# A change to a kernel

A Trainium2 kernel in raw Bass. Each change is traced through the code before it is run; then its result is given, and at the end why.

## The inputs

From the reference program:

~~~python
kernel_name = 'mk_adj_preln_d4_adj_r2_848ea0'
~~~

The reference program's inputs, by name, type and shape:

~~~text
x: float32 [64, 128, 384]
adj: float32 [64, 128, 128]
L0_gnn_Wq: float32 [384, 384]
L0_gnn_bq: float32 [384]
L0_gnn_Wk: float32 [384, 384]
L0_gnn_bk: float32 [384]
L0_gnn_Wv: float32 [384, 384]
L0_gnn_bv: float32 [384]
L0_gnn_beta: float32 []
L1_gnn_W_left: float32 [384, 384]
L1_gnn_b_left: float32 [384]
L1_gnn_W_self: float32 [384, 384]
L1_gnn_b_self: float32 [384]
L1_gnn_W_right: float32 [384, 384]
L1_gnn_b_right: float32 [384]
L1_gnn_gamma: float32 [384]
L1_gnn_beta: float32 [384]
L2_gnn_Wl: float32 [2, 384, 384]
L2_gnn_bl: float32 [2, 384]
L2_gnn_Ws: float32 [2, 384, 384]
L2_gnn_bs: float32 [2, 384]
L2_gnn_Wr: float32 [2, 384, 384]
L2_gnn_br: float32 [2, 384]
L2_gnn_ln_w: float32 [2, 384]
L2_gnn_ln_b: float32 [2, 384]
L3_gnn_Wq: float32 [384, 384]
L3_gnn_Wk: float32 [384, 384]
L3_gnn_Wv: float32 [384, 384]
L3_gnn_bv: float32 [384]
L3_gnn_Wo: float32 [384, 384]
L3_gnn_bo: float32 [384]
~~~

## The kernel

This version passes the check below. Parts that the changes do not touch are left out, as marked.

~~~python
from contextlib import ExitStack
import numpy as np
import concourse.bass as bass
from concourse import mybir
F32 = mybir.dt.float32
F16 = mybir.dt.float16
I32 = mybir.dt.int32
ALU = mybir.AluOpType
ACT = mybir.ActivationFunctionType
AX = mybir.AxisListType
G = 64
P = 128
D = 384
C = D // P
H = 12
HD = D // H
# ... lines 17 to 27 left out
class Turn:
    def __init__(self, eng, phase, t, values=None):
        self.eng, self.phase, self.t, self.values = eng, phase, t, values
# ... lines 31 to 39 left out
    def done(self, k=0, each=1, base=None):
        base = self.phase.base if base is None else base
# ... lines 42 to 54 left out
    def __init__(self, base=0, first=2, last=2, after=0):
        self.base, self.first, self.last, self.after = base, first, last, after
# ... lines 57 to 69 left out
class TwoLayerPhase(Phase):
# ... lines 71 to 79 left out
    def run(self, eng, step):
        for t in range(self.first):
            step(Turn(eng, self, t))
        with eng.Fori(self.first // 2 + 1, G - 1) as i:
            values = {"i": i}
            step(Turn(eng, self, (2, -1), values))
            step(Turn(eng, self, (2, 0), values))
        for t in range(self.tasks - self.last, self.tasks + self.after):
            step(Turn(eng, self, t))
def wait(eng, sem, value):
    if isinstance(value, int) and value <= 0:
        return
    eng.wait_ge(sem, value)
# ... lines 93 to 96 left out
def build(nc, ins, out):
    with ExitStack() as ctx:
        def sb(stack, name, shape, dt=F32):
            return stack.enter_context(nc.sbuf_tensor(name, shape, dt))
        semaphores = {}
        def sem(name):
            if name not in semaphores:
                semaphores[name] = ctx.enter_context(nc.semaphore(name))
            return semaphores[name]
        banks = [ctx.enter_context(nc.psum_tensor(f"bank{b}", [P, 512], F32)) for b in range(8)]
        x = sb(ctx, "x", [P, G, D])
        raw = sb(ctx, "raw_weights", [P, 6, C, D])
        raw_bias = sb(ctx, "raw_bias", [P, 10, D])
# ... lines 110 to 118 left out
        scale = sb(ctx, "weight_scale", [P, 4])
        unscale = sb(ctx, "weight_unscale", [P, 4])
        tables_ready = sem("tables_ready")
        weights_loaded = sem("weights_loaded")
# ... lines 123 to 135 stand in the diff
                self.work = [(k, c) for k in sorted(self.group_of) for c in range(C)]
                self.to_reduce = [(g, n, raw[:, k]) for g, (ms, _) in enumerate(groups) for n, k in enumerate(ms)]
                self.to_reduce += [(g, len(ms), raw_bias[:, bs[0]:bs[-1] + 1]) for g, (ms, bs) in enumerate(groups) if bs]
                self.to_load = [(raw[:, k], src.rearrange("(c p) n -> p c n", p=P)) for k, src in enumerate(matrices)]
                self.to_load += [(raw_bias[:, k] if src.shape[-1] > 1 else raw_bias[:, k, 0:1], src.partition_broadcast(P))
                                 for k, src in enumerate(biases)]
                self.begun = False
            def load(self, sp, number=None):
                for dst, src in self.to_load[:number]:
                    sp.dma_start(dst, src).then_inc(weights_loaded, 16)
                    weights_asked[0] += 16
                del self.to_load[:number]
                self.all_loaded = weights_asked[0]
            def link(self, dve, ins_):
                self.count["chain"] += 1
                ins_.then_inc(w_chain, 1)
                dve.wait_ge(w_chain, self.count["chain"])
            def largest(self, dve, number=None):
# ... lines 154 to 156 left out
                    dve.wait_ge(weights_loaded, self.all_loaded)
                last = None
                for g, n, src in self.to_reduce[:number]:
                    last = dve.tensor_reduce(amax[:, g, n:n + 1], src, AX.XY, ALU.max, apply_absolute_value=True)
# ... lines 161 to 178 stand in the diff
                dve.wait_ge(w_all_max, self.n_prepared + 1)
                self.link(dve, dve.tensor_scalar(pow2[:, :].bitcast(I32), gall[:, :].bitcast(I32), EXPONENT, None,
                                                 ALU.bitwise_and))
                self.link(dve, dve.tensor_scalar(pow2[:, :], pow2[:, :], 2.0 ** -60, None, ALU.max))
                self.link(dve, dve.reciprocal(scale[:, :], pow2[:, :]))
                dve.tensor_scalar(scale[:, :], scale[:, :], TOP, None, ALU.mult)
                dve.tensor_scalar(unscale[:, :], pow2[:, :], 1.0 / TOP, None, ALU.mult).then_inc(w_scaled, 1)
                dve.wait_ge(w_scaled, self.n_prepared + 1)
            def find_largest_of_all(self, pool):
                pool.wait_ge(w_reduced, self.n_prepared + 1)
                pool.partition_all_reduce(gall[:, :], gmax[:, :], P, bass.bass_isa.ReduceOp.max).then_inc(w_all_max, 1)
            def _source(self, n, k, c):
                return banks[n % 6][:, 0:D] if self.transposed else raw[:, k, c]
            def split_low(self, dve):
                for n, (k, c) in enumerate(self.work):
                    dve.wait_ge(w_hi_ready, self.n_split + n + 1)
                    g = self.group_of[k]
                    dve.scalar_tensor_tensor(out=self.w_lo[:, k, c], in0=self._source(n, k, c), scalar=scale[:, g:g + 1],
                                             in1=self.w_hi[:, k, c], op0=ALU.mult, op1=ALU.subtract).then_inc(w_lo_ready, 1)
            def split_high(self, act):
                act.wait_ge(w_scaled, self.n_prepared + 1)
                for n, (k, c) in enumerate(self.work):
# ... lines 201 to 203 left out
                    act.activation(self.w_hi[:, k, c], self._source(n, k, c), ACT.Copy,
                                   scale=scale[:, g:g + 1]).then_inc(w_hi_ready, 1)
            def turn(self, pe):
                pe.wait_ge(weights_loaded, self.all_loaded)
                for n, (k, c) in enumerate(self.work):
                    if n >= 6:
                        pe.wait_ge(w_lo_ready, self.n_split + n - 5)
                    for e in range(C):
                        mm = pe.transpose(banks[n % 6][:, c128(e)], raw[:, k, e, c128(c)], ident[:, :])
                    mm.then_inc(w_turned, 1)
            def bias_rows_high(self, act, rows, parts):
                act.wait_ge(w_scaled, self.n_prepared + 1)
                for n, biases, g in parts:
                    act.activation(rows[:, n:n + len(biases)], raw_bias[:, biases[0]:biases[-1] + 1], ACT.Copy,
                                   scale=scale[:, g:g + 1]).then_inc(w_bias, 1)
                    self.count["bias"] += 1
            def bias_rows_low(self, dve, rows, parts):
                dve.wait_ge(w_bias, self.bias_before + len(parts))
                for n, biases, g in parts:
                    low = rows[32:33, n:n + len(biases)]
                    dve.scalar_tensor_tensor(out=low, in0=raw_bias[32:33, biases[0]:biases[-1] + 1],
                                             scalar=scale[32:33, g:g + 1], in1=low, op0=ALU.mult,
                                             op1=ALU.subtract).then_inc(w_kept, 1)
        def make_tables(pool):
            made = sem("tables_made")
# ... lines 229 to 237 left out
            pool.affine_select(out=ident[:, :], in_=ident[:, :], compare_op=ALU.not_equal, fill=1.0,
                               base=0, pattern=[[-1, P]], channel_multiplier=1)
            pool.affine_select(out=beside[:, 0, :], in_=beside[:, 0, :], compare_op=ALU.is_gt, fill=0.0,
                               base=0, pattern=[[-1, P]], channel_multiplier=1)
            pool.affine_select(out=beside[:, 1, :], in_=beside[:, 1, :], compare_op=ALU.is_gt, fill=0.0,
                               base=0, pattern=[[1, P]], channel_multiplier=-1).then_inc(tables_ready, 1)
        def attention(tag, weights, last_layer, next_weights, extras, bias_rows=None, v_bias=None, minus_beta=None, out_bias=None):
            w_hi, w_lo = weights.w_hi, weights.w_lo
            with ExitStack() as s:
# ... lines 247 to 251 left out
                bias = sb(s, f"{tag}_minus_score_bias", [P, 2, P])
# ... lines 253 to 305 left out
                phase = Phase(G, first=4, after=2) if last_layer else Phase(0, last=4, after=2)
                def hTs(n_, k, c):
                    return hT[0][:, n_.slot(k), c128(c)], hT[1][:, n_.slot(k), c128(c)]
                with nc.Block() as block:
                    @block.sync
                    def _(sp):
# ... lines 312 to 319 left out
                        def write(n_, k):
                            before, ready = n_.done(k - 1, 16, base=0), n_.done(k, base=0)
                            wait_apart(sp, (out_written, before), (result_ready, ready))
                            sp.dma_start(out[n_.graph(k)], result[:, n_.slot(k), :]).then_inc(out_written, 16)
                        def step(n_):
# ... lines 325 to 335 left out
                            if next_weights and isinstance(n_.t, int) and n_.t < 2:
                                weights.ready(sp)
# ... lines 338 to 340 left out
                        phase.run(sp, step)
# ... lines 342 to 344 left out
                    def _(pool):
# ... lines 346 to 350 left out
                        def norm(n_, k):
# ... lines 352 to 355 left out
                            pool.tensor_tensor(ln[:, 1:2], ve[:, 1:2], ln[:, 0:1], ALU.mult).then_inc(ln_ready, 1)
                        def add_to_x(n_, k):
                            wait(pool, attended_ready, n_.done(k))
                            wait(pool, x_done, n_.done(k - 1))
                            pool.tensor_tensor(xsum[:, :], attended[:, :], v_bias[:, :], ALU.add).then_inc(xsum_ready, 1)
# ... lines 361 to 363 left out
                        def add_out_bias(n_, k):
                            wait_apart(pool, (result_ready, n_.done(k - 1, base=0)))
                            pool.tensor_tensor(xsum[:, :], x[:, n_.graph(k), :], out_bias[:, :], ALU.add).then_inc(xsum_ready, 1)
                        def fold_scores(n_):
                            wait(pool, max_ready[C - 1], n_.done())
                            wait(pool, quarter_ready, n_.done(-1, base=0))
                            pool.tensor_tensor(half[:, :, :], scores[:, :, 0:P // 2], scores[:, :, P // 2:P],
                                               ALU.add).then_inc(half_ready, 1)
                            wait(pool, half_ready, n_.done(base=0))
                            wait(pool, ssum_ready, n_.done(-1, base=0))
                            pool.tensor_tensor(quarter[:, :, :], half[:, :, 0:P // 4], half[:, :, P // 4:P // 2],
                                               ALU.add).then_inc(quarter_ready, 1)
                        def step(n_):
                            if isinstance(n_.t, int) and n_.t == 0:
# ... lines 378 to 383 stand in the diff
                            if n_.has(2):
                                norm(n_, 2)
                            if last_layer and n_.has(0):
                                fold_scores(n_)
                        phase.run(pool, step)
                    @block.scalar
                    def _(act):
                        act.preload_act_table(ACT.Exp)
                        act.wait_ge(tables_ready, 1)
                        def normed(n_, k):
                            wait_apart(act, (ln_ready, n_.done(k)), (hT_psum, n_.done(k - 1)))
                            act.activation(h[:, :], x[:, n_.graph(k), :], ACT.Relu, bias=ln[:, 1:2],
                                           scale=ln[:, 0:1]).then_inc(h_ready, 1)
# ... lines 397 to 400 left out
                        def exponents(n_, k, c):
                            wait(act, max_ready[c], n_.done(k))
                            wait(act, pT_psum[c], n_.done(k - 2))
                            for i in range(HC * c, HC * c + HC):
                                last = act.activation(probs[:, n_.slot(k), i, :], scores[:, i, :], ACT.Exp,
                                                      bias=nmax[:, n_.slot(k), i:i + 1], scale=-1.0)
                            last.then_inc(probs_ready[c], 1)
                        def q_split(n_, k):
                            wait(act, q_psum, n_.done(k))
                            act.activation(qT[0][:, :], q_bank[:, 0:D], ACT.Copy, scale=q_unscale[:, 0:1]).then_inc(q_hi, 1)
                        def k_split(n_, k):
                            wait(act, k_psum, n_.done(k))
                            act.activation(kT[0][:, :], k_bank[:, 0:D], ACT.Copy, scale=unscale[:, 1:2]).then_inc(k_hi, 1)
# ... lines 414 to 422 left out
                        def o_split(n_, k):
                            wait(act, oT_psum, n_.done(k, base=0))
# ... lines 425 to 459 left out
                    def _(dve):
# ... lines 461 to 473 left out
                        def drop_masked(n_, k):
                            wait(dve, adj_loaded, n_.done(k, 16))
                            if not last_layer:
                                wait(dve, bias_ready, n_.done(k - 1))
                                dve.tensor_scalar(drop[:, :], adj_tile[:, n_.slot(k), :], 0.0, -MASKED, ALU.is_le,
                                                  ALU.mult).then_inc(drop_ready, 1)
                        def score_bias(n_, k):
                            a = adj_tile[:, n_.slot(k), :]
                            if last_layer:
                                dve.tensor_scalar(bias[:, n_.slot(k), :], a, -1.0, None, ALU.mult).then_inc(bias_ready, 1)
                            else:
                                wait(dve, drop_ready, n_.done(k))
                                dve.scalar_tensor_tensor(out=bias[:, n_.slot(k), :], in0=a, scalar=minus_beta[:, 0:1],
                                                         in1=drop[:, :], op0=ALU.mult, op1=ALU.add).then_inc(bias_ready, 1)
                        def turned_lo(n_, k):
                            wait(dve, hT_hi, n_.done(k))
                            dve.tensor_tensor(hT[1][:, n_.slot(k), :], hT_bank[:, 0:D], hT[0][:, n_.slot(k), :],
                                              ALU.subtract).then_inc(hT_lo, 1)
# ... lines 492 to 503 left out
                        def score_sums(n_, k):
                            wait(dve, quarter_ready, n_.done(k, base=0))
                            dve.tensor_reduce(ssum[:, :], quarter[:, :, :], AX.X, ALU.add).then_inc(ssum_ready, 1)
                        def nonzero_sums(n_, k):
                            wait(dve, ssum_ready, n_.done(k, base=0))
                            dve.tensor_scalar(nonzero[:, :], ssum[:, :], 0.0, None, ALU.not_equal).then_inc(nonzero_ready, 1)
                        def kept_rows(n_, k):
                            wait(dve, nonzero_ready, n_.done(k, base=0))
                            dve.scalar_tensor_tensor(out=keep[:, n_.slot(k), :], in0=nmax[:, n_.slot(k), :], scalar=0.0,
                                                     in1=nonzero[:, :], op0=ALU.not_equal, op1=ALU.max).then_inc(keep_ready, 1)
                        def q_split(n_, k):
                            wait(dve, q_hi, n_.done(k))
                            dve.scalar_tensor_tensor(out=qT[1][:, :], in0=q_bank[:, 0:D], scalar=q_unscale[:, 0:1],
                                                     in1=qT[0][:, :], op0=ALU.mult, op1=ALU.subtract).then_inc(q_lo, 1)
                        def k_split(n_, k):
                            wait(dve, k_hi, n_.done(k))
                            dve.scalar_tensor_tensor(out=kT[1][:, :], in0=k_bank[:, 0:D], scalar=unscale[:, 1:2],
                                                     in1=kT[0][:, :], op0=ALU.mult, op1=ALU.subtract).then_inc(k_lo, 1)
                        def v_split(n_, k):
                            wait(dve, v_hi, n_.done(k))
                            dve.tensor_tensor(v[1][:, n_.slot(k), :, 0:HD], v_bank[:, 0:D].rearrange("p (h e) -> p h e", h=H),
                                              v[0][:, n_.slot(k), :, 0:HD], ALU.subtract).then_inc(v_lo, 1)
                        def p_split(n_, k, c):
                            wait(dve, pT_hi[c], n_.done(k))
                            hs = slice(HC * c, HC * c + HC)
                            dve.tensor_tensor(pT[1][:, hs, :], pT_banks[c][:, :].rearrange("p (h q) -> p h q", h=HC),
                                              pT[0][:, hs, :], ALU.subtract).then_inc(pT_lo[c], 1)
# ... lines 531 to 533 left out
                        def row_scales(n_, k):
                            wait(dve, rsum_ready, n_.done(k))
                            if last_layer:
                                wait(dve, keep_ready, n_.done(k, base=0))
                                dve.scalar_tensor_tensor(out=rnorm[:, :], in0=rsum[:, :], scalar=unscale[:, 2:3],
                                                         in1=keep[:, n_.slot(k), :], op0=ALU.mult, op1=ALU.mult).then_inc(rnorm_ready, 1)
                            else:
                                dve.tensor_scalar(rnorm[:, :], rsum[:, :], unscale[:, 2:3], None, ALU.mult).then_inc(rnorm_ready, 1)
                        def attend(n_, k):
                            wait(dve, rnorm_ready, n_.done(k))
                            wait(dve, oT_psum if last_layer else xsum_ready, n_.done(k - 1, base=0))
                            dve.tensor_tensor(attended[:, :].rearrange("p (h e) -> p h e", h=H), pv[:, :, 0:HD],
                                              rnorm[:, :].unsqueeze(2).to_broadcast([P, H, HD]), ALU.mult).then_inc(attended_ready, 1)
                        def o_split(n_, k):
                            wait(dve, oT_hi, n_.done(k, base=0))
                            dve.tensor_tensor(oT[1][:, :], oT_bank[:, 0:D], oT[0][:, :], ALU.subtract).then_inc(oT_lo, 1)
                        def add_result(n_, k):
                            wait(dve, o_psum, n_.done(k, base=0))
                            wait(dve, xsum_ready, n_.done(k))
                            wait(dve, out_written, n_.done(k - 2, 16, base=0))
                            dve.scalar_tensor_tensor(out=result[:, n_.slot(k), :], in0=o_bank[:, 0:D], scalar=unscale[:, 3:4],
                                                     in1=xsum[:, :], op0=ALU.mult, op1=ALU.add).then_inc(result_ready, 1)
                        def step(n_):
                            if isinstance(n_.t, int) and n_.t == 0:
                                for k in (0, 1):
                                    stats(n_, k)
                                    mean_var(n_, k)
                                    var_eps(n_, k)
                                turned_lo(n_, 0)
                                weights.find_scales(dve)
# ... lines 564 to 572 stand in the diff
                                k_split(n_, 0)
                            if n_.has(-2):
                                row_sums(n_, -2)
                            if n_.has(1):
# ... lines 577 to 606 left out
                            if last_layer and n_.has(-1):
                                kept_rows(n_, -1)
                            if last_layer and n_.has(-2):
                                add_result(n_, -2)
                            if n_.has(-1):
                                for c in range(C):
# ... lines 613 to 621 left out
                    def _(pe):
                        pe.wait_ge(tables_ready, 1)
                        def turn_h(n_, k):
                            wait(pe, hT_lo, n_.done(k - 1))
                            if last_layer:
                                wait(pe, result_ready, n_.done(k - 4, base=0))
# ... lines 628 to 631 left out
                        def project_turned(n_, k, w, bank, ready):
# ... lines 633 to 640 left out
                            mm.then_inc(ready, 1)
                        def project_v(n_, k):
                            wait(pe, v_lo, n_.done(k - 1))
                            if last_layer:
                                wait(pe, oT_lo, n_.done(k - 2, base=0))
                            for c in range(C):
                                mm = three_products(pe, v_bank[:, 0:D], hTs(n_, k, c), (w_hi[:, 2, c], w_lo[:, 2, c]),
                                                    first=c == 0, last=c == C - 1)
                            mm.then_inc(v_psum, 1)
                        def score(n_):
                            wait_apart(pe, (q_lo, n_.done()), (k_lo, n_.done()))
                            for m in range(C):
                                for a, b in ((0, 0), (0, 1), (1, 0)):
                                    for j in range(HC):
                                        rows = slice(HD * j, HD * j + HD)
                                        mm = pe.matmul(s_banks[j][:, c128(m)], qT[a][rows, c128(m)], kT[b][rows, c128(m)],
# ... lines 657 to 663 left out
                        def attend(n_, k):
                            wait(pe, v_lo, n_.done(k))
                            for c in range(C):
# ... lines 667 to 673 left out
                        def turn_o(n_, k):
                            wait(pe, attended_ready, n_.done(k))
                            wait(pe, v_lo, n_.done(k + 1 if n_.has(k + 1) else k))
                            for c in range(C):
                                mm = pe.transpose(oT_bank[:, c128(c)], attended[:, c128(c)], ident[:, :])
                            mm.then_inc(oT_psum, 1)
                        def project_out(n_, k):
                            wait(pe, oT_lo, n_.done(k, base=0))
                            if n_.has(k + 3):
                                wait(pe, hT_lo, n_.done(k + 3))
                            for c in range(C):
                                mm = three_products(pe, o_bank[:, 0:D], (oT[0][:, c128(c)], oT[1][:, c128(c)]),
                                                    (w_hi[:, 3, c], w_lo[:, 3, c]), first=c == 0, last=c == C - 1)
                            mm.then_inc(o_psum, 1)
                        def step(n_):
# ... lines 689 to 698 stand in the diff
                                project_turned(n_, 0, 1, k_bank, k_psum)
                            if n_.has(0):
                                score(n_)
# ... lines 702 to 709 left out
                            if n_.has(0):
                                wait(pe, max_ready[C - 1], n_.done())
                            if n_.has(-1):
                                for c in range(C):
# ... lines 714 to 723 left out
                        phase.run(pe, step)
# ... lines 725 to 732 left out
        def directed(tag, phase, graph_base, weights, extras, bias_rows, tables, next_weights):
            w_hi, w_lo = weights.w_hi, weights.w_lo
            with ExitStack() as s:
# ... lines 736 to 775 left out
                with nc.Block() as block:
                    @block.sync
                    def _(sp):
                        def step(n_):
# ... lines 780 to 783 left out
                            if isinstance(n_.t, int) and 1 <= n_.t < phase.first:
                                weights.ready(sp)
                                next_weights.load(sp, None if n_.t == phase.first - 1 else 2)
                        phase.run(sp, step)
                    @block.gpsimd
                    def _(pool):
                        pool.wait_ge(tables_ready, 1)
                        def norm(n_, k):
# ... lines 792 to 795 left out
                            pool.tensor_tensor(ln[:, 1:2], ve[:, 1:2], ln[:, 0:1], ALU.mult).then_inc(d["ln_ready"], 1)
                        def ctx_norm(n_, k):
# ... lines 798 to 801 left out
                            pool.tensor_tensor(cln[:, 1:2], cve[:, 1:2], cln[:, 0:1], ALU.mult).then_inc(d["cln_ready"], 1)
                        def sides_lo(n_):
                            wait(pool, d["a_hi"], n_.done())
                            pool.tensor_tensor(sidesv[1][:, :, :], sides[:, :, :], sidesv[0][:, :, :],
                                               ALU.subtract).then_inc(d["a_lo"], 1)
                        def right_lo(n_):
                            wait(pool, d["r_hi"], n_.done())
                            pool.tensor_tensor(rightv[1][:, :], right[:, :], rightv[0][:, :], ALU.subtract).then_inc(d["r_lo"], 1)
                        def gain(n_, k):
                            wait(pool, d["o_ready"], n_.done(k))
                            wait(pool, d["tail_ready"], n_.done(k - 1))
                            pool.tensor_tensor(og[:, :], o[:, :], tables[n_.kind(k)][0], ALU.mult).then_inc(d["gained"], 1)
# ... lines 814 to 819 left out
                                    wait(pool, d["x_done"], n_.graph_done(k - 1, graph_base))
                            pool.tensor_tensor(ob[:, :], og[:, :], tables[n_.kind(k)][1], ALU.add).then_inc(d["tail_ready"], 1)
                        def step(n_):
                            if isinstance(n_.t, int) and n_.t == 0:
# ... lines 824 to 829 stand in the diff
                            if n_.has(0):
                                sides_lo(n_)
                                right_lo(n_)
                            if n_.has(-1):
# ... lines 834 to 837 left out
                        phase.run(pool, step)
                    @block.scalar
                    def _(act):
                        act.preload_act_table(ACT.Exp)
                        act.wait_ge(tables_ready, 1)
                        def normed(n_, k):
                            wait_apart(act, (d["ln_ready"], n_.graph_done(k, graph_base)), (d["hT_psum"], n_.done(k - 1)))
                            act.activation(h[:, :], x[:, n_.graph(k), :], ACT.Relu, bias=ln[:, 1:2],
                                           scale=ln[:, 0:1]).then_inc(d["h_ready"], 1)
# ... lines 847 to 849 left out
                        def exponent(n_):
                            wait(act, d["nmax_ready"], n_.done())
                            wait(act, d["den_ready"], n_.done(-1))
                            act.activation(e[:, :], u_bank[:, 0:P], ACT.Exp, bias=nmax[:, 0:1], scale=scalev,
# ... lines 854 to 861 left out
                        def weighted_own(n_):
# ... lines 863 to 865 left out
                            act.activation(own[:, :], s_bank[:, 0:D], ACT.Copy, scale=diag[:, 0:1]).then_inc(d["own_ready"], 1)
                        def norm_ctx(n_, k):
                            wait(act, d["cln_ready"], n_.done(k))
                            wait(act, d["gained"], n_.done(k - 1))
                            act.activation(o[:, :], cx[:, :], ACT.Identity, bias=cln[:, 1:2],
                                           scale=cln[:, 0:1]).then_inc(d["o_ready"], 1)
# ... lines 872 to 902 left out
                    def _(dve):
# ... lines 904 to 909 left out
                        def var_eps(n_, k):
# ... lines 911 to 913 left out
                            dve.tensor_scalar(ve[:, 1:2], mv[:, 0:1], -1.0, None, ALU.mult).then_inc(d["var_ready"], 1)
                        def turned_lo(n_, k):
                            wait(dve, d["hT_hi"], n_.done(k))
                            dve.tensor_tensor(hT[1][:, n_.slot(k), :], hT_bank[:, 0:D], hT[0][:, n_.slot(k), :],
                                              ALU.subtract).then_inc(d["hT_lo"], 1)
                        def row_max(n_):
# ... lines 920 to 922 left out
                            dve.tensor_scalar(nmax[:, :], nraw[:, :], scalev, None, ALU.mult).then_inc(d["nmax_ready"], 1)
# ... lines 924 to 932 left out
                        def denominator(n_):
                            dve.scalar_tensor_tensor(out=den[:, :], in0=zsum[:, :], scalar=1e-10, in1=tsum[:, :],
                                                     op0=ALU.mult, op1=ALU.add).then_inc(d["den_ready"], 1)
                        def scaled_denominator(n_):
                            wait(dve, d["den_ready"], n_.done())
                            g = group[n_.kind()]
                            dve.tensor_scalar(scaled_den[:, :], den[:, :], scale[:, g:g + 1], None,
                                              ALU.mult).then_inc(d["scaled_den_ready"], 1)
                        def scaled_eps(n_):
                            wait(dve, d["scaled_den_ready"], n_.done())
                            dve.scalar_tensor_tensor(out=eps[:, :], in0=scaled_den[:, :], scalar=EPS_LN, in1=scaled_den[:, :],
                                                     op0=ALU.mult, op1=ALU.mult).then_inc(d["eps_ready"], 1)
                        def part_sides(n_):
                            wait(dve, d["a_lo"], n_.done(-1))
                            wait(dve, d["eT_psum"], n_.done())
                            dve.tensor_tensor(sides[:, :, :], e_bank[:, 0:P].unsqueeze(1).to_broadcast([P, 2, P]),
                                              beside[:, :, :], ALU.mult).then_inc(d["a_sum"], 1)
                        def left_lo(n_):
                            wait(dve, d["l_hi"], n_.done())
                            dve.tensor_tensor(leftv[1][:, :], left[:, :], leftv[0][:, :], ALU.subtract).then_inc(d["l_lo"], 1)
                        def biased(n_, psum_sem, sum_sem, lo_sem, full, bank, bias):
                            wait(dve, psum_sem, n_.done())
                            wait(dve, lo_sem, n_.done(-1))
                            dve.tensor_tensor(full[:, :], bank[:, 0:D], bias, ALU.add).then_inc(sum_sem, 1)
# ... lines 957 to 967 left out
                        def context_var_eps(n_, k):
# ... lines 969 to 972 left out
                            dve.tensor_scalar(cve[:, 1:2], cmv[:, 0:1], -1.0, None, ALU.mult).then_inc(d["cvar_ready"], 1)
# ... lines 974 to 978 left out
                        def step(n_):
                            stats_ahead = n_.has(2) and n_.kind(2) != "second"
                            if isinstance(n_.t, int) and n_.t == 0:
                                for k in (0, 1):
                                    stats(n_, k)
                                    mean_var(n_, k)
# ... lines 985 to 992 stand in the diff
                                row_max(n_)
                            if n_.has(-1):
                                context_stats(n_, -1)
# ... lines 996 to 1020 left out
                            if isinstance(n_.t, int) and n_.t >= phase.tasks - phase.last:
                                next_weights.largest(dve, 1 if n_.has(0) else 2)
                        phase.run(dve, step)
                    @block.tensor
                    def _(pe):
# ... lines 1026 to 1042 left out
                        def project(n_, part, bank, ready):
# ... lines 1044 to 1053 left out
                            mm.then_inc(ready, 1)
                        def step(n_):
                            if isinstance(n_.t, int) and n_.t == 0:
                                turn_h(n_, 0)
                                weights.turn(pe)
                                weights.ready(pe)
# ... lines 1060 to 1078 left out
                        phase.run(pe, step)
        def names(prefix, *rest):
            return [ins[f"{prefix}_gnn_{r}"] for r in rest]
        W0 = Weights(names("L0", "Wq", "Wk", "Wv"), names("L0", "bq", "bk", "bv", "beta"),
# ... lines 1083 to 1088 left out
        W3 = Weights(names("L3", "Wq", "Wk", "Wv", "Wo"), names("L3", "bv", "bo"), [([k], []) for k in range(4)], True)
        with ExitStack() as s:
            w_hi, w_lo = (sb(s, f"L0_w_{a}", [P, 3, C, D], F16) for a in ("hi", "lo"))
            bias_rows = sb(s, "L0_bias_rows", [P, 2, D], F16)
# ... lines 1093 to 1105 stand in the diff
        for tag, phase, base, weights, next_weights, kinds in (
                ("L1", Phase(0, first=4, last=6, after=2), 0, W1, W2, ("only",)),
                ("L2", TwoLayerPhase(G, first=3, last=3, after=2), G, W2, W3, ("first", "second"))):
            with ExitStack() as s:
                w_hi, w_lo = (sb(s, f"{tag}_w_{a}", [P, 3 * len(kinds), C, D], F16) for a in ("hi", "lo"))
                bias_rows = sb(s, f"{tag}_bias_rows", [P, len(kinds), D], F16)
                kept_rows = sb(s, f"{tag}_gain_offset_biases", [P, len(kinds), 4, D])
# ... lines 1113 to 1139 stand in the diff
                    mm = three_products(pe, banks[6][:, 0:D], (bvT16[0][:, c, :], bvT16[1][:, c, :]),
# ... lines 1141 to 1155 stand in the diff
        "L2_gnn_ln_w", "L2_gnn_ln_b", "L3_gnn_Wq", "L3_gnn_Wk", "L3_gnn_Wv", "L3_gnn_bv", "L3_gnn_Wo", "L3_gnn_bo"]
def kernel(**inputs):
    import concourse.bacc as bacc
    from concourse.bass_utils import run_bass_kernel_spmd
# ... lines 1160 to 1171 left out
~~~

## The check

Each version is built for the chip and then run in the instruction-level simulator with its race detector on. The run must end, and the outputs must be finite and agree with the reference within bounds. A version can fail by a data race, a semaphore race, a deadlock, NaN or inf, wrong values, a read of memory that it has not written, or a refusal by the build. The simulator fills memory that was never written with NaN and refuses most reads of bytes that still belong to an earlier tile.

## Change 1, to the kernel above

~~~diff
--- before.py
+++ after.py
@@ -123,13 +123,13 @@
         weights_asked = [0]
         w_chain, w_reduced, w_all_max, w_scaled = sem("w_chain"), sem("w_reduced"), sem("w_all_max"), sem("w_scaled")
         w_turned, w_hi_ready, w_lo_ready = sem("w_turned"), sem("w_hi"), sem("w_lo")
-        w_bias, w_kept = sem("w_bias"), sem("w_kept")
+        w_bias, w_kept, w_kept_by_pool = sem("w_bias"), sem("w_kept"), sem("w_kept_by_pool")
         def wait_apart(eng, *awaited):
             eng.wait_ge(tables_ready, 1)
             for semaphore, value in awaited:
                 wait(eng, semaphore, value)
         class Weights:
-            count = {"phases": 0, "turned": 0, "split": 0, "chain": 0, "kept": 0, "bias": 0}
+            count = {"phases": 0, "turned": 0, "split": 0, "chain": 0, "kept": 0, "kept_by_pool": 0, "bias": 0}
             def __init__(self, matrices, biases, groups, transposed):
                 self.matrices, self.biases, self.groups, self.transposed = matrices, biases, groups, transposed
                 self.group_of = {k: g for g, (ms, _) in enumerate(groups) for k in ms}
@@ -161,18 +161,21 @@
                 del self.to_reduce[:number]
                 if last:
                     self.link(dve, last)
-            def begin(self, w_hi, w_lo, keeps):
+            def begin(self, w_hi, w_lo, keeps, keeps_of_pool):
                 self.w_hi, self.w_lo = w_hi, w_lo
                 self.n_prepared, self.n_turned, self.n_split = (self.count[k] for k in ("phases", "turned", "split"))
                 self.count["phases"] += 1
                 self.count["split"] += len(self.work)
                 self.count["turned"] += len(self.work) if self.transposed else 0
                 self.count["kept"] += keeps
+                self.count["kept_by_pool"] += keeps_of_pool
+                self.all_kept_by_pool = self.count["kept_by_pool"]
                 self.bias_before = self.count["bias"]
                 self.all_split, self.all_kept = self.count["split"], self.count["kept"]
             def ready(self, eng):
                 eng.wait_ge(w_lo_ready, self.all_split)
                 eng.wait_ge(w_kept, self.all_kept)
+                eng.wait_ge(w_kept_by_pool, self.all_kept_by_pool)
             def find_scales(self, dve):
                 self.largest(dve)
                 dve.tensor_reduce(gmax[:, :], amax[:, :, :], AX.X, ALU.max).then_inc(w_reduced, 1)
@@ -378,6 +381,8 @@
                                 norm(n_, 0)
                                 norm(n_, 1)
                                 weights.find_largest_of_all(pool)
+                                if "pool" in extras:
+                                    extras["pool"](pool)
                                 weights.ready(pool)
                             if n_.has(-2):
                                 (add_out_bias if last_layer else add_to_x)(n_, -2)
@@ -564,9 +569,12 @@
                                 dve.tensor_scalar(q_unscale[:, :], unscale[:, 0:1], -float((D if last_layer else HD) ** -0.5),
                                                   None, ALU.mult).then_inc(setup, 1)
                                 turned_lo(n_, 1)
+                                extras["dve_before"](dve)
                                 weights.split_low(dve)
                                 dve.wait_ge(setup, setups)
-                                extras["dve"](dve)
+                                if "dve_after" in extras:
+                                    extras["dve_after"](dve)
+                                weights.ready(dve)
                                 drop_masked(n_, 0)
                                 score_bias(n_, 0)
                                 q_split(n_, 0)
@@ -689,10 +697,12 @@
                             if isinstance(n_.t, int) and n_.t == 0:
                                 turn_h(n_, 0)
                                 turn_h(n_, 1)
+                                if "pe_before" in extras:
+                                    extras["pe_before"](pe)
                                 if weights.transposed:
                                     weights.turn(pe)
-                                if "pe" in extras:
-                                    extras["pe"](pe)
+                                if "pe_after" in extras:
+                                    extras["pe_after"](pe)
                                 weights.ready(pe)
                                 pe.wait_ge(setup, setups)
                                 project_turned(n_, 0, 0, q_bank, q_psum)
@@ -824,6 +834,7 @@
                                 norm(n_, 0)
                                 norm(n_, 1)
                                 weights.find_largest_of_all(pool)
+                                extras["pool"](pool)
                                 weights.ready(pool)
                             if n_.has(-1):
                                 ctx_norm(n_, -1)
@@ -985,8 +996,9 @@
                                     var_eps(n_, k)
                                 turned_lo(n_, 0)
                                 weights.find_scales(dve)
+                                extras["dve_before"](dve)
                                 weights.split_low(dve)
-                                extras["dve"](dve)
+                                weights.ready(dve)
                             if n_.has(-1):
                                 context(n_, -1)
                             if n_.has(0):
@@ -1093,13 +1105,13 @@
             v_bias = sb(s, "L0_bias_v", [P, D])
             minus_beta = sb(s, "L0_minus_beta", [P, 1])
             rows_of = [(0, [0], 0), (1, [1], 1)]
-            def keep_biases(dve):
-                W0.bias_rows_low(dve, bias_rows, rows_of)
-                dve.tensor_copy(v_bias[:, :], raw_bias[:, 2]).then_inc(w_kept, 1)
-                dve.tensor_scalar(minus_beta[:, :], raw_bias[:, 3, 0:1], -1.0, None, ALU.mult).then_inc(w_kept, 1)
-                dve.wait_ge(w_kept, W0.all_kept)
-            W0.begin(w_hi, w_lo, 4)
-            extras = {"dve": keep_biases, "act": lambda act: W0.bias_rows_high(act, bias_rows, rows_of)}
+            def keep_v_bias(pool):
+                pool.tensor_copy(v_bias[:, :], raw_bias[:, 2]).then_inc(w_kept_by_pool, 1)
+                pool.tensor_scalar(minus_beta[:, :], raw_bias[:, 3, 0:1], -1.0, None, ALU.mult).then_inc(w_kept_by_pool, 1)
+            W0.begin(w_hi, w_lo, 2, 2)
+            extras = {"act": lambda act: W0.bias_rows_high(act, bias_rows, rows_of),
+                      "dve_before": lambda dve: W0.bias_rows_low(dve, bias_rows, rows_of),
+                      "pool": keep_v_bias}
             attention("L0", W0, False, W1, extras, bias_rows=bias_rows, v_bias=v_bias, minus_beta=minus_beta)
         for name in d:
             d[name] = sem(f"dg_{name}")
@@ -1113,27 +1125,36 @@
                 rows_of = [(n, [5 * n + 1], n) for n in range(len(kinds))]
                 def bias_rows_high(act, weights=weights, rows=bias_rows, rows_of=rows_of):
                     weights.bias_rows_high(act, rows, rows_of)
-                def keep_biases(dve, weights=weights, rows=bias_rows, rows_of=rows_of, kept=kept_rows):
+                def bias_rows_low(dve, weights=weights, rows=bias_rows, rows_of=rows_of):
                     weights.bias_rows_low(dve, rows, rows_of)
-                    for n in range(len(rows_of)):
-                        dve.tensor_copy(kept[:, n, 0:2], raw_bias[:, 5 * n + 3:5 * n + 5]).then_inc(w_kept, 1)
+                def keep_rows(pool, weights=weights, number=len(kinds), kept=kept_rows):
+                    pool.wait_ge(w_scaled, weights.n_prepared + 1)
+                    for n in range(number):
+                        pool.tensor_copy(kept[:, n, 0:2], raw_bias[:, 5 * n + 3:5 * n + 5]).then_inc(w_kept_by_pool, 1)
                         for m, b in ((2, 0), (3, 2)):
-                            dve.tensor_scalar(kept[:, n, m], raw_bias[:, 5 * n + b], scale[:, n:n + 1], None,
-                                              ALU.mult).then_inc(w_kept, 1)
-                    dve.wait_ge(w_kept, weights.all_kept)
-                weights.begin(w_hi, w_lo, 4 * len(kinds))
-                directed(tag, phase, base, weights, {"dve": keep_biases, "act": bias_rows_high}, bias_rows,
+                            pool.tensor_scalar(kept[:, n, m], raw_bias[:, 5 * n + b], scale[:, n:n + 1], None,
+                                               ALU.mult).then_inc(w_kept_by_pool, 1)
+                weights.begin(w_hi, w_lo, len(kinds), 3 * len(kinds))
+                extras = {"act": bias_rows_high, "dve_before": bias_rows_low, "pool": keep_rows}
+                directed(tag, phase, base, weights, extras, bias_rows,
                          {kind: [kept_rows[:, n, m] for m in range(4)] for n, kind in enumerate(kinds)}, next_weights)
         with ExitStack() as s:
             w_hi, w_lo = (sb(s, f"L3_w_{a}", [P, 4, C, D], F16) for a in ("hi", "lo"))
             out_bias = sb(s, "L3_out_bias", [P, D])
             bvT16 = [sb(s, f"L3_bvT_{a}", [P, C, P], F16) for a in ("hi", "lo")]
             bv_turned, bv_split, bv_summed = sem("bv_turned"), sem("bv_split"), sem("bv_summed")
-            W3.begin(w_hi, w_lo, 1)
-            def multiply_v_bias(pe):
+            W3.begin(w_hi, w_lo, 1, 0)
+            def turn_v_bias(pe):
                 for c in range(C):
                     mm = pe.transpose(banks[6][:, c128(c)], raw_bias[:, 0, c128(c)], ident[:, :])
                 mm.then_inc(bv_turned, 1)
+            def split_v_bias(dve):
+                dve.wait_ge(bv_turned, 1)
+                turned_bv = banks[6][:, 0:D].rearrange("p (c q) -> p c q", c=C)
+                dve.tensor_copy(bvT16[0][:, :, :], turned_bv).then_inc(bv_split, 1)
+                dve.wait_ge(bv_split, 1)
+                dve.tensor_tensor(bvT16[1][:, :, :], turned_bv, bvT16[0][:, :, :], ALU.subtract).then_inc(bv_split, 1)
+            def multiply_v_bias(pe):
                 pe.wait_ge(bv_split, 2)
                 pe.wait_ge(w_lo_ready, W3.all_split)
                 for c in range(C):
@@ -1141,15 +1162,12 @@
                                         (w_hi[:, 3, c], w_lo[:, 3, c]), first=c == 0, last=c == C - 1)
                 mm.then_inc(bv_summed, 1)
             def keep_out_bias(dve):
-                dve.wait_ge(bv_turned, 1)
-                turned_bv = banks[6][:, 0:D].rearrange("p (c q) -> p c q", c=C)
-                dve.tensor_copy(bvT16[0][:, :, :], turned_bv).then_inc(bv_split, 1)
-                dve.wait_ge(bv_split, 1)
-                dve.tensor_tensor(bvT16[1][:, :, :], turned_bv, bvT16[0][:, :, :], ALU.subtract).then_inc(bv_split, 1)
                 dve.wait_ge(bv_summed, 1)
                 dve.scalar_tensor_tensor(out=out_bias[:, :], in0=banks[6][:, 0:D], scalar=unscale[:, 3:4],
                                          in1=raw_bias[:, 1], op0=ALU.mult, op1=ALU.add).then_inc(w_kept, 1)
-            attention("L3", W3, True, None, {"dve": keep_out_bias, "pe": multiply_v_bias}, out_bias=out_bias)
+            extras = {"pe_before": turn_v_bias, "dve_before": split_v_bias, "pe_after": multiply_v_bias,
+                      "dve_after": keep_out_bias}
+            attention("L3", W3, True, None, extras, out_bias=out_bias)
 _INS = ["x", "adj", "L0_gnn_Wq", "L0_gnn_bq", "L0_gnn_Wk", "L0_gnn_bk", "L0_gnn_Wv", "L0_gnn_bv", "L0_gnn_beta",
         "L1_gnn_W_left", "L1_gnn_b_left", "L1_gnn_W_self", "L1_gnn_b_self", "L1_gnn_W_right", "L1_gnn_b_right",
         "L1_gnn_gamma", "L1_gnn_beta", "L2_gnn_Wl", "L2_gnn_bl", "L2_gnn_Ws", "L2_gnn_bs", "L2_gnn_Wr", "L2_gnn_br",
~~~

### Trace

1. The hunks in order.
- Setup: semaphore `w_kept_by_pool` and a count of that name.
- `begin`/`ready`: a fourth argument, the target `all_kept_by_pool`, and one more wait.
- `attention` Pool: optional `extras["pool"]` between `find_largest_of_all` and `ready`.
- `attention` DVE: `dve_before` ahead of `split_low`, optional `dve_after`, then `weights.ready(dve)`.
- `attention` PE: `pe_before` ahead of `weights.turn`, `pe_after` behind it.
- `directed`: `extras["pool"]` on Pool; `dve_before`, `split_low`, `ready` on DVE.
- L0: `v_bias`, `minus_beta` written on Pool. L1/L2: `kept_rows` written on Pool.
- L3: `turn_v_bias` (bank 6), `split_v_bias` (`bvT16`), `multiply_v_bias` (bank 6), `keep_out_bias` (`out_bias`).

2. Do the semaphore counts match?
- `w_kept`: `bias_rows_low` adds one per part. L0 has 2 parts, L1 1, L2 2, and L3 adds 1 in `keep_out_bias`. The `begin` values are 2, `len(kinds)` = 1 then 2, and 1, so the targets run 2, 3, 5, 6.
- `w_kept_by_pool`: L0 adds 2. Each kind adds one copy and two `tensor_scalar`, 3 in all, so L1 adds 3, L2 6, L3 0. Targets are 2, 5, 11, 11.

Increments and targets agree in every phase. Each semaphore now has one incrementing engine, so no target can be met by the other engine's work.

3. L0 on Pool reads `raw_bias[:, 2]` and `raw_bias[:, 3, 0:1]` with no wait on `weights_loaded`. Is the load ordered before the read? Pool has passed `pool.wait_ge(w_reduced, self.n_prepared + 1)`, here 1. DVE raises it by the `gmax` reduction, after `largest` waited with `dve.wait_ge(weights_loaded, self.all_loaded)` and linked its reductions. That wait is for the whole total of DMA increments, a multiple of 16 per DMA, so all bias rows have landed. The chain load, DVE, `w_reduced`, Pool orders the read.

4. Who reads the two L0 results? `add_to_x` reads `v_bias` on Pool, after `weights.ready(pool)`, which waits for `w_kept_by_pool` >= 2. That wait also covers Q7 cores running at different paces. `score_bias` reads `minus_beta` on DVE after the new `weights.ready(dve)`. Both reads stand behind the completion count.

5. L1/L2 `keep_rows` reads `scale[:, n:n + 1]`. Pool waits `w_scaled` >= `n_prepared + 1`: 2 in L1, 3 in L2. DVE writes `scale`, then `unscale` with the increment; the Trainium skill's VectorE page says a next op does not start until the pipe empties unless it is not held. ACT's `split_high` reads `scale` behind this same wait. The two DVE writes share start partition 0 in SBUF with their inputs, so by that page's held rule the second is not guaranteed held, but VectorE is strict FIFO and the increment belongs to the later instruction. The Pool read depends on nothing beyond that FIFO completion.

Could Pool's wait close a cycle? `w_scaled` needs `w_all_max`, and Pool issues that all-reduce before `extras["pool"]`. DVE does not wait for Pool between. No cycle arises.

6. Are the Pool operands legal? `kept[:, n, 0:2]` is `[P, 2, D]` against `raw_bias[:, 5n+3:5n+5]`, `[P, 2, D]`. For n = 0 the rows are 3..4; for n = 1, 8..9, within 10. The scaled rows are 0, 2, 5, 7. All are fp32 in SBUF; no PSUM operand reaches Pool. Shapes and memory are in order.

7. Can the next phase's load overwrite `raw_bias` too early? SP calls `weights.ready(sp)` before `next_weights.load`, and `ready` now waits for Pool's count as well. ACT's bias-row reads precede `w_bias`, which `bias_rows_low` awaits before it raises `w_kept`. The overwrite is held behind every reader.

8. `bias_rows_low` now precedes `split_low`. It waits `w_bias` >= `bias_before + len(parts)`. ACT supplies this in `extras["act"]`, whose call site is left out (425–459, 872–902).
- If that call precedes `split_high`, ACT needs only `w_scaled`, and DVE gets through.
- If it follows, L1 has 9 works: PE's `turn` at n = 6 waits `w_lo_ready` for `n_split + 1`, and DVE would still be in `bias_rows_low`. ACT would then wait for the seventh turn, closing a cycle.

The printed lines do not decide between the orders. In L0, `if weights.transposed` guards the turn; the value for W0 is unseen. This stays the main open risk, not a shown fault.

9. L3 `turn_v_bias` now runs before `weights.turn` and its `pe.wait_ge(weights_loaded, ...)`. Does PE read `raw_bias` unordered? Near the end of L2, DVE runs `next_weights.largest(dve, ...)`, whose first call contains the load wait. In L3, `turn_h(n_, 1)` makes PE wait `hT_lo` for k = 0, raised by DVE's `turned_lo(n_, 0)`, later in DVE program order. The load therefore precedes the transpose through DVE. The condition at 154–156 is unseen, but `begun` and the indentation point to a first-call wait.

10. Bank 6: does the early transpose hit data still in use? It writes columns 0..383 of `banks[6]` right after `turn_h(n_, 1)`. If `hT_bank` were bank 6, ACT and DVE could be reading it. Formerly the turn's waits on `w_lo_ready` put it behind `turned_lo(n_, 1)`. `weights.turn` writes banks 0 to 5 straight after `turn_h`, so `hT_bank` is presumably 6 or 7; its definition is left out. This too remains open.

11. Does L3 make progress? PE: `turn_v_bias`, `turn`, `multiply_v_bias`. DVE: `split_v_bias` waits `bv_turned` 1, already issued by PE before any wait on `w_lo_ready`. DVE then runs 12 split steps, which free PE's turns n = 6..11. PE waits `bv_split` 2 and `w_lo_ready` full, then writes bank 6 and raises `bv_summed`. DVE had finished reading bank 6 at `bv_split` 2. `keep_out_bias` waits `bv_summed`, then raises `w_kept` to 6, and all `ready` calls pass. Between the two DVE instructions on `bvT16`, `dve.wait_ge(bv_split, 1)` orders write and read.

12. `out_bias` is read by Pool in `add_out_bias` after `ready(pool)`. In L3 `"pool" in extras` is false and the 11 was reached in L2, so Pool waits for `w_kept` 6 alone. DVE waits on Pool for the all-reduce there. The values computed are the same expressions on the same operands as before.

13. Weighing: counts, loads, overwrites and operands close. Two places rest on unseen lines: ACT's order of bias rows against `split_high`, which could hang in L1, and the bank of `hT_bank`, which could race in L3. No printed line shows either fault. The riskiest new access is Pool's unguarded-looking read of `raw_bias`, closed by `pool.wait_ge(w_reduced, self.n_prepared + 1)`. The forecast is a pass, with a hang as the next likeliest end.

Verdict before the run: it passes the check (chance of passing: 71 in 100).

### Result

The version passed the check.

## Why change 1 passed

A near version failed with a data race:

~~~text
RaceCondition: Single-core race (core 0)
WRITE(weight_scale) without proper synchronization with prior op READ(weight_scale) which is Pool instruction #287, but this WRITE is only synchronized with Pool instructions through #283.
Prior Instruction I-2756 :  PL TensorScalarPtr out=[dt.float32@L1_gain_offset_biases_set+1152:[[1536, 128], [1, 384]]] in=[dt.float32@raw_bias_set+768:[[3840, 128], [1, 384]], dt.float32@weight_scale_set:[[4, 128], [1, 1]]] op0=AluOpType.mult reverse0=False op1=AluOpType.bypass reverse1=False apply_transpose=False is_tensor_scalar_addr=False is_scalar_tensor_tensor=False is_tensor_tensor_scan=False negate_second_output=False  update:S[w_kept_by_pool]++1
[cut]
~~~

From that version to this one:

~~~diff
--- before.py
+++ after.py
@@ -1128,5 +1128,6 @@
                 def bias_rows_low(dve, weights=weights, rows=bias_rows, rows_of=rows_of):
                     weights.bias_rows_low(dve, rows, rows_of)
-                def keep_rows(pool, number=len(kinds), kept=kept_rows):
+                def keep_rows(pool, weights=weights, number=len(kinds), kept=kept_rows):
+                    pool.wait_ge(w_scaled, weights.n_prepared + 1)
                     for n in range(number):
                         pool.tensor_copy(kept[:, n, 0:2], raw_bias[:, 5 * n + 3:5 * n + 5]).then_inc(w_kept_by_pool, 1)
~~~

The place easiest to break is the Pool read of `scale[:, n:n + 1]` in `keep_rows`. On DVE this work came after `find_scales` in the same queue; on Pool it follows `find_largest_of_all`. DVE waits for that all-reduce through `w_all_max` and only then rewrites `scale` by `reciprocal` and `tensor_scalar`. Only `pool.wait_ge(w_scaled, weights.n_prepared + 1)` puts the Pool read after these writes.

The near version lacks that line. Its message names Pool instruction #287, which writes `L1_gain_offset_biases_set+1152` (1152 = 3 × 384, so `kept[:, 0, 3]`) from `raw_bias_set+768` (row 2) and `weight_scale_set`. The racing write is ordered with Pool only through #283. The message does not name the writer; it is likely one of L1's two DVE writes of `scale`, and #283 likely the all-reduce behind `w_all_max`. Without the wait, Pool may read L0's scale or a half-updated one.

Later rewrites are covered too: `weights.ready(dve)` waits for `w_kept_by_pool`, so DVE reaches the next phase's `find_scales` after the Pool reads completed. The rule comes from the message and the code: a write must be synchronized with another engine's read of the same bytes, here by a semaphore.

The trace in hindsight. The forecast was right. Step 5 decided it: it takes the `scale` read, gives the targets 2 in L1 and 3 in L2, and shows no cycle. Step 7's order of load and readers and the counts of step 2 (2, 3, 5, 6 and 2, 5, 11, 11) recount correctly.

Step 12 is false in "Pool waits for `w_kept` 6 alone": `ready` also waits for `w_lo_ready` at `self.all_split`. Step 13 ranks the `raw_bias` read as riskiest; the near run failed on `scale`.

Steps 8, 9 and 10 rested on left-out lines, step 10 also on a guess about `hT_bank`. The pass settles both open doubts for the simulator: no hang in L1 from the order of `extras["act"]`, and no race on bank 6 in L3. The chip was not run.

To carry over. When work that reads a shared buffer rewritten each phase moves to another engine, check that the new engine waits for this phase's writer, and that the next rewrite waits for the new reader's completion count.
